# A change to a kernel

A Trainium2 kernel in Tile for eight cores. Each change is traced through the code before it is run; then its result is given, and at the end why.

## The reference

~~~python
import numpy as np
import jax
import jax.numpy as jnp
def _softmax(x, axis=-1):
    return jax.nn.softmax(x, axis=axis)
def _gelu(x):
    return jax.nn.gelu(x, approximate=True)
def _silu(x):
    return jax.nn.silu(x)
def _sigmoid(x):
    return jax.nn.sigmoid(x)
def _layernorm(x, axis=-1, eps=1e-05):
    m = jnp.mean(x, axis=axis, keepdims=True)
    v = jnp.var(x, axis=axis, keepdims=True)
    return (x - m) / jnp.sqrt(v + eps)
def _scatter_add(tgt, idx, src, axis=0):
    return tgt.at[idx].add(src)
def _segment_sum(src, seg, n):
    return jax.ops.segment_sum(src, seg, n)
kernel_name = 'mk_seq_postln_d1_jaxref_r8_f42381'
def setup_float32(seed: int=0):
    np.random.seed(seed)
    _w = jnp.asarray
    def _L0_attn_setup():
        import jax, jax.numpy as jnp
        import numpy as np
        HIDDEN = 512
        NUM_HEADS = 32
        HEAD_DIM = HIDDEN // NUM_HEADS
        def _fp8_roundtrip(x):
            return x.astype(jnp.float8_e4m3fn).astype(jnp.float32)
        key = jax.random.key(0)
        ks = jax.random.split(key, 10)
        B, S = (2, 512)
        hidden_states = jax.random.normal(ks[0], (B, S, HIDDEN), dtype=jnp.float32)
        scale = 0.02
        def lin(kw, kb):
            w = jax.random.normal(kw, (HIDDEN, HIDDEN), dtype=jnp.float32) * scale
            b = jax.random.normal(kb, (HIDDEN,), dtype=jnp.float32) * scale
            return (w, b)
        wq, bq = lin(ks[1], ks[2])
        wk, bk = lin(ks[3], ks[4])
        wv, bv = lin(ks[5], ks[6])
        wl, bl = lin(ks[7], ks[8])
        wq, bq = (_fp8_roundtrip(wq), _fp8_roundtrip(bq))
        wk, bk = (_fp8_roundtrip(wk), _fp8_roundtrip(bk))
        wv, bv = (_fp8_roundtrip(wv), _fp8_roundtrip(bv))
        return {'hidden_states': hidden_states, 'wq': wq, 'bq': bq, 'wk': wk, 'bk': bk, 'wv': wv, 'bv': bv, 'wl': wl, 'bl': bl}
    _L0_attn_in = _L0_attn_setup()
    def _L0_ffn_setup():
        import jax, jax.numpy as jnp
        import numpy as np
        NF4_CODE = jnp.array([-1.0, -0.6961928009986877, -0.5250730514526367, -0.39491748809814453, -0.28444138169288635, -0.18477343022823334, -0.09105003625154495, 0.0, 0.07958029955625534, 0.16093020141124725, 0.24611230194568634, 0.33791524171829224, 0.44070982933044434, 0.5626170039176941, 0.7229568362236023, 1.0], dtype=jnp.float32)
        BLOCKSIZE = 64
        def nf4_quant_dequant(w):
            shape = w.shape
            flat = w.reshape(-1, BLOCKSIZE)
            absmax = jnp.max(jnp.abs(flat), axis=1, keepdims=True)
            normalized = flat / jnp.where(absmax == 0, 1.0, absmax)
            bounds = (NF4_CODE[:-1] + NF4_CODE[1:]) * 0.5
            idx = jnp.searchsorted(bounds, normalized)
            return (NF4_CODE[idx] * absmax).reshape(shape)
        key = jax.random.key(0)
        k1, k2, k3, kx = jax.random.split(key, 4)
        D, H = (512, 1376)
        scale = 0.02
        w1 = jax.random.normal(k1, (H, D), jnp.float32) * scale
        w2 = jax.random.normal(k2, (H, D), jnp.float32) * scale
        w3 = jax.random.normal(k3, (D, H), jnp.float32) * scale
        x = jax.random.normal(kx, (2, 256, D), jnp.float32)
        return {'x': x, 'w1': w1, 'w2': w2, 'w3': w3}
    _L0_ffn_in = _L0_ffn_setup()
    _d = {'L0_attn_hidden_states': _L0_attn_in['hidden_states'], 'L0_attn_wq': _L0_attn_in['wq'], 'L0_attn_bq': _L0_attn_in['bq'], 'L0_attn_wk': _L0_attn_in['wk'], 'L0_attn_bk': _L0_attn_in['bk'], 'L0_attn_wv': _L0_attn_in['wv'], 'L0_attn_bv': _L0_attn_in['bv'], 'L0_attn_wl': _L0_attn_in['wl'], 'L0_attn_bl': _L0_attn_in['bl'], 'L0_ffn_w1': _L0_ffn_in['w1'], 'L0_ffn_w2': _L0_ffn_in['w2'], 'L0_ffn_w3': _L0_ffn_in['w3']}
    _x0 = _d['L0_attn_hidden_states']
    _d['L0_attn_hidden_states'] = jax.random.normal(jax.random.fold_in(jax.random.key(0), 1), (4, 512, 512), dtype=_x0.dtype)
    del _x0
    return _d
def reference_float32(L0_attn_hidden_states, L0_attn_wq, L0_attn_bq, L0_attn_wk, L0_attn_bk, L0_attn_wv, L0_attn_bv, L0_attn_wl, L0_attn_bl, L0_ffn_w1, L0_ffn_w2, L0_ffn_w3):
    def _L0_attn_ref(hidden_states, wq, bq, wk, bk, wv, bv, wl, bl):
        import jax, jax.numpy as jnp
        import numpy as np
        HIDDEN = 512
        NUM_HEADS = 32
        HEAD_DIM = HIDDEN // NUM_HEADS
        def _fp8_roundtrip(x):
            return x.astype(jnp.float8_e4m3fn).astype(jnp.float32)
        B, S, E = hidden_states.shape
        H, D = (NUM_HEADS, HEAD_DIM)
        q = (hidden_states @ wq.T + bq).reshape(B, S, H, D)
        k = (hidden_states @ wk.T + bk).reshape(B, S, H, D)
        v = (hidden_states @ wv.T + bv).reshape(B, S, H, D)
        latent = hidden_states @ wl.T + bl
        scores = jnp.einsum('bshd,bstd->bsht', q, k) / np.sqrt(D).astype(np.float32)
        probs = jax.nn.softmax(scores, axis=-1)
        context = jnp.einsum('bsht,bstd->bshd', probs, v).reshape(B, S, E)
        return context
    def _L0_ffn_ref(x, w1, w2, w3):
        import jax, jax.numpy as jnp
        import numpy as np
        NF4_CODE = jnp.array([-1.0, -0.6961928009986877, -0.5250730514526367, -0.39491748809814453, -0.28444138169288635, -0.18477343022823334, -0.09105003625154495, 0.0, 0.07958029955625534, 0.16093020141124725, 0.24611230194568634, 0.33791524171829224, 0.44070982933044434, 0.5626170039176941, 0.7229568362236023, 1.0], dtype=jnp.float32)
        BLOCKSIZE = 64
        def nf4_quant_dequant(w):
            shape = w.shape
            flat = w.reshape(-1, BLOCKSIZE)
            absmax = jnp.max(jnp.abs(flat), axis=1, keepdims=True)
            normalized = flat / jnp.where(absmax == 0, 1.0, absmax)
            bounds = (NF4_CODE[:-1] + NF4_CODE[1:]) * 0.5
            idx = jnp.searchsorted(bounds, normalized)
            return (NF4_CODE[idx] * absmax).reshape(shape)
        dq1 = nf4_quant_dequant(w1)
        dq2 = nf4_quant_dequant(w2)
        dq3 = nf4_quant_dequant(w3)
        gate = jnp.einsum('bsd,hd->bsh', x, dq1)
        up = jnp.einsum('bsd,hd->bsh', x, dq2)
        h = jax.nn.silu(gate) * up
        return jnp.einsum('bsh,dh->bsd', h, dq3)
    x = L0_attn_hidden_states
    x = _layernorm(x + _L0_attn_ref(x, L0_attn_wq, L0_attn_bq, L0_attn_wk, L0_attn_bk, L0_attn_wv, L0_attn_bv, L0_attn_wl, L0_attn_bl), axis=-1)
    x = _layernorm(x + _L0_ffn_ref(x, L0_ffn_w1, L0_ffn_w2, L0_ffn_w3), axis=-1)
    return x
_drawn_inputs = setup_float32
def setup_float32(seed=0):
    import zlib
    import numpy as np
    out = dict(_drawn_inputs(seed))
    spreads = {}
    factors = {'L0_attn_wq': 3.195,
     'L0_attn_bq': 8.0,
     'L0_attn_wk': 2.993,
     'L0_attn_bk': 8.0,
     'L0_attn_bv': 8.0}
    for name, (base, spread) in spreads.items():
        noise = np.random.default_rng([zlib.crc32(name.encode()), seed]).standard_normal(out[name].shape)
        drawn = base * np.exp(spread * noise) if base else spread * noise
        out[name] = jnp.asarray(drawn.astype(out[name].dtype))
    for name, factor in factors.items():
        out[name] = (out[name] * factor).astype(out[name].dtype)
    return out
def setup_inputs():
    return {k: jnp.asarray(v).astype(jnp.bfloat16) for k, v in setup_float32(0).items()}
def reference(**inputs):
    out = reference_float32(**{k: v.astype(jnp.float32) for k, v in inputs.items()})
    return jax.tree.map(lambda v: v.astype(jnp.bfloat16), out)
~~~

## The kernel

This version passes the check below.

~~~python
import numpy as np
from concourse import mybir
from concourse.masks import make_identity
bf = mybir.dt.bfloat16
f32 = mybir.dt.float32
i16 = mybir.dt.int16
A = mybir.AluOpType
F = mybir.ActivationFunctionType
X = mybir.AxisListType.X
NF4 = np.array([-1.0, -0.6961928009986877, -0.5250730514526367, -0.39491748809814453,
                -0.28444138169288635, -0.18477343022823334, -0.09105003625154495, 0.0,
                0.07958029955625534, 0.16093020141124725, 0.24611230194568634,
                0.33791524171829224, 0.44070982933044434, 0.5626170039176941,
                0.7229568362236023, 1.0], dtype=np.float32)
BOUNDS = (NF4[:-1] + NF4[1:]) * np.float32(0.5)
KEY = 32767.0
GROUPS = [list(range(8))]
ACT_A = (3, 7, 11)
ACT_B = (1, 4, 7, 10, 13)
def _bf16(v):
    u = np.array(v, np.float32).view(np.uint32)
    u = (u + 0x7FFF + ((u >> 16) & 1)) & 0xFFFF0000
    return float(u.astype(np.uint32).view(np.float32))
def _steps():
    out = [None] * 15
    at = 0.0
    for k in range(7, 15):
        d = _bf16(float(NF4[k + 1]) - at)
        at += d
        out[k] = (float(BOUNDS[k]) * KEY, A.is_gt, d)
    at = 0.0
    for k in range(6, -1, -1):
        d = _bf16(float(NF4[k]) - at)
        at += d
        out[k] = (float(BOUNDS[k]) * KEY, A.is_le, d)
    return out
def input_shard_spec():
    a = ("core_a", "core_b", "hbm")
    return {
        "L0_attn_hidden_states": (("core_a", "core_b"), "hbm", None),
        "L0_ffn_w1": (None, a),
        "L0_ffn_w2": (None, a),
        "L0_ffn_w3": (a, None),
    }
def kernel(tc, ins, outs):
    nc = tc.nc
    E = mybir.EngineType
    with tc.sbuf_pool(name="cst", bufs=1) as cst, tc.sbuf_pool(name="wk", bufs=2) as wk, \
            tc.sbuf_pool(name="stp", bufs=6) as stp, tc.psum_pool(name="pp", bufs=1) as pp, \
            tc.manual_schedule(engines={E.PE, E.Activation, E.DVE, E.Pool, E.SP}):
        _body(tc, ins, outs, cst, wk, stp, pp)
def _body(tc, ins, outs, cst, wk, stp, pp):
    nc = tc.nc
    V, S, P, T = nc.vector, nc.scalar, nc.gpsimd, nc.tensor
    x = ins["L0_attn_hidden_states"].rearrange("a s c -> (a s) c")
    w1, w2, w3 = ins["L0_ffn_w1"], ins["L0_ffn_w2"], ins["L0_ffn_w3"]
    out = outs[0].rearrange("a s c -> (a s) c")
    steps = _steps()
    def banks(b, n, name, dt=f32):
        return pp.tile([128, n, 512 if dt == f32 else 1024], dt, name=name, offset=2048 * b)
    warm = cst.tile([128, 512], bf, name="warm")
    V.memset(warm[:], 0.0)
    act0 = cst.tile([128, 1], f32, name="act0")
    wa = cst.tile([128, 2, 11, 64], bf, name="wa")
    for i, w in enumerate((w1, w2)):
        nc.sync.dma_start(out=wa[0:125, i, :, :], in_=w[0:1375, :].rearrange("(p t) c -> p t c", t=11))
        nc.scalar.dma_start(out=wa[125:128, i, :, :], in_=w[1375:1376, :].unsqueeze(0).broadcast_to([3, 11, 64]))
    S.activation(act0[:], warm[:, 0:1], F.Exp)
    xT = cst.tile([128, 4, 256], bf, name="xT")
    wqkvT = [cst.tile([128, 4, 512], bf, name=f"w{n}T") for n in "qkv"]
    nc.sync.dma_start_transpose(wqkvT[0][:], ins["L0_attn_wq"][:, :])
    nc.sync.dma_start_transpose(xT[:], x)
    nc.sync.dma_start_transpose(wqkvT[1][:], ins["L0_attn_wk"][:, :])
    nc.sync.dma_start_transpose(wqkvT[2][:], ins["L0_attn_wv"][:, :])
    wb = cst.tile([128, 26, 32], bf, name="wb")
    V.memset(wb[:], 0.0)
    w3f = w3.rearrange("d h -> (d h)").rearrange("(r f) -> r f", f=2752)
    wbf = wb[:].rearrange("p b c -> p (b c)")
    nc.sync.dma_start(out=wbf[0:32, 32:800], in_=w3f[:, 0:768])
    nc.sync.dma_start(out=wbf[32:64, 0:832], in_=w3f[:, 1344:2176])
    nc.sync.dma_start(out=wbf[64:96, 32:672], in_=w3f[:, 768:1408])
    nc.sync.dma_start(out=wbf[96:128, 0:640], in_=w3f[:, 2112:2752])
    xtok = cst.tile([128, 2, 512], bf, name="xtok")
    nc.sync.dma_start(out=xtok[:], in_=x.rearrange("(t p) c -> p t c", p=128))
    ident = cst.tile([128, 128], bf, name="ident")
    make_identity(nc, ident[:])
    bias = cst.tile([128, 3, 512], bf, name="bias")
    for i, n in enumerate(("q", "k", "v")):
        src = ins[f"L0_attn_b{n}"].rearrange("(a n) -> a n", a=1)
        u = (0, 64, 0)[i]
        nc.gpsimd.dma_start(out=bias[u:u + 33:32, i, :], in_=src.broadcast_to([2, 512]))
    one0 = cst.tile([128, 128], bf, name="one0")
    V.memset(one0[:], 1.0)
    nhalf = cst.tile([128, 1], f32, name="nhalf")
    V.memset(nhalf[:], -0.5)
    thr = cst.tile([128, 15], f32, name="thr")
    scaled = {}
    for k in sorted(set(ACT_A) | set(ACT_B)):
        V.memset(thr[:, k:k + 1], -steps[k][0])
        scaled[k] = cst.tile([128, 128], bf, name=f"sc{k}")
        V.tensor_scalar(scaled[k][:], ident[:], abs(steps[k][2]) * 0.5, None, op0=A.mult)
    base = {name: sum(steps[k][2] * 0.5 for k in ks) for name, ks in (("a", ACT_A), ("b", ACT_B))}
    qd = cst.tile([128, 16, 32, 2], bf, name="qd")
    kd = []
    for t in range(2):
        z = cst.tile([128, 16, 32, 2], bf, name=f"kd{t}")
        P.memset(z[:, :, 16 - 16 * t:32 - 16 * t, :].rearrange("p a d b -> p a (d b)"), 0.0)
        kd.append(z)
    v2, v2z = [], []
    for t in range(2):
        z = cst.tile([128, 32, 18], bf, name=f"v2{t}")
        P.memset(z[:, :, 16:18], 1.0)
        v2.append(z)
        v2z.append(cst.tile([128, 32, 4, 18], bf, name=f"v2z{t}"))
    P.memset(v2z[0][:].rearrange("p j c d -> p (j c d)"), 0.0)
    class Dequant:
        def __init__(self, name, keyf, width, act, matmuls, pool):
            self.name, self.keyf, self.width, self.mm, self.pool = name, keyf, width, matmuls, pool
            self.dve = [k for k in range(15) if k not in act]
            self.act = list(act)
            self.left = 15
            self.n = 0
        def _acc(self, src, eye):
            self.mm(src, eye, self.n == 0, self.n == self.left - 1)
            self.n += 1
        def step(self, n=1):
            for _ in range(n):
                k = self.dve.pop(0)
                th, op, d = steps[k]
                src = self.pool.tile([128, self.width], bf, name="step" + self.name)
                V.tensor_scalar(src[:], self.keyf, th, d, op0=op, op1=A.mult)
                self._acc(src, ident)
        def sign(self):
            k = self.act.pop(0)
            src = self.pool.tile([128, self.width], bf, name="step" + self.name)
            S.activation(src[:], self.keyf, F.Sign, bias=thr[:, k:k + 1])
            return lambda: self._acc(src, scaled[k])
    W12 = cst.tile([128, 8, 1376], bf, name="W12")
    W3T = cst.tile([128, 8, 11, 64], bf, name="W3T")
    every = cst.tile([128, 8, 2, 512], bf, name="every")
    ama = cst.tile([128, 12, 2], bf, name="ama")
    V.memset(ama[:, 11, :], 0.0)
    keya = cst.tile([128, 11, 2, 64], i16, name="keya")
    rca = cst.tile([128, 11, 2], f32, name="rca")
    for w in range(2):
        V.tensor_reduce(ama[:, 0:11, w], wa[:, w], axis=X, op=A.max, apply_absolute_value=True)
        V.tensor_scalar(rca[:, :, w], ama[:, 0:11, w], 1.2e-38, None, op0=A.max)
        V.reciprocal(rca[:, :, w], rca[:, :, w])
    for w in range(2):
        V.scalar_tensor_tensor(keya[:, :, w, :], wa[:, w], KEY, rca[:, :, w].unsqueeze(2).broadcast_to([128, 11, 64]),
                               op0=A.mult, op1=A.mult)
    xTp = cst.tile([128, 4, 2, 4, 32], bf, name="xTp")
    for n in range(4):
        P.tensor_copy(xTp[:, n], xT[:, n, :].rearrange("p (t j c) -> p t c j", t=2, c=4))
    P.memset(v2z[1][:].rearrange("p j c d -> p (j c d)"), 0.0)
    D = banks(0, 4, "Da")
    def mm_a(src, eye, start, stop):
        for j in range(4):
            n = 384 if j < 3 else 256
            for i in range(4):
                p = slice(32 * i, 32 * i + 32)
                T.matmul(D[32 * j:32 * j + 32, i, 0:n], lhsT=eye[p, p], rhs=src[p, 384 * j:384 * j + n],
                         start=start, stop=stop)
    x1s, x1T = [None, None], cst.tile([128, 2, 8, 128], bf, name="x1T")
    def layernorm(r, o):
        st = wk.tile([128, 6], f32, name="st")
        V.bn_stats(st[:], r)
        mv = wk.tile([128, 2], f32, name="mv")
        V.bn_aggr(mv[:], st[:])
        ve = wk.tile([128, 1], f32, name="ve")
        V.tensor_scalar(ve[:], mv[:, 1:2], 1e-5, None, op0=A.add)
        rs = wk.tile([128, 1], f32, name="rs")
        P.tensor_tensor(out=rs[:], in0=ve[:], in1=nhalf[:], op=A.pow)
        return lambda: V.tensor_scalar(o, r, mv[:, 0:1], rs[:], op0=A.subtract, op1=A.mult)
    qT = cst.tile([128, 32, 32], bf, name="qT")
    kz = cst.tile([128, 2, 32, 32], bf, name="kz")
    def turn(dst, src):
        V.transpose(dst.rearrange("p j h -> p (j h)").bitcast(f32).rearrange("p (j a) -> p a j", a=16),
                    src[:].rearrange("p a d b -> p (a d b)").bitcast(f32).rearrange("p (a d) -> p a d", a=16))
    def proj_bias(jobs):
        for ps, n, u in jobs:
            T.matmul(ps, lhsT=one0[u:u + 1, :], rhs=bias[u:u + 1, n, :], start=True, stop=False)
    def proj(ps, n, t):
        for c in range(4):
            l = xT[:, c, 128 * t:128 * t + 128] if n < 2 else xTp[:, c, t].rearrange("p c j -> p (c j)")
            T.matmul(ps, lhsT=l, rhs=wqkvT[n][:, c, :], start=False, stop=(c == 3))
    def evict_qk(ps, z, t):
        S.copy(z[:, :, 16 * t:16 * t + 16, :].rearrange("p a d b -> p a b d"),
               ps.rearrange("p (a b d) -> p a b d", a=16, b=2))
    def evict_v(ps, t):
        vt = wk.tile([128, 512], bf, name="vt")
        S.copy(vt[:], ps)
        return vt
    def turn_v(vt, t):
        V.transpose(v2[t][:].rearrange("p j d -> p (j d)").bitcast(f32).rearrange("p (j d) -> p d j", d=9)[:, 0:8, :],
                    vt[:].bitcast(f32).rearrange("p (t d) -> p d t", d=8))
    def spread_v(t):
        for c in range(4):
            cs = slice(32 * c, 32 * c + 32)
            P.tensor_copy(v2z[t][cs, :, c, :], v2[t][cs, :, :])
    def scores(sc):
        for m in range(8):
            for c in range(4):
                for g in range(4):
                    gs = slice(32 * g, 32 * g + 32)
                    T.matmul(sc[32 * c:32 * c + 32, g, 64 * m:64 * m + 64], lhsT=qT[gs, 4 * m + c, :],
                             rhs=kz[gs, :, 4 * m + c, :], start=(m == 0), stop=False, skip_group_check=True)
    class Attention:
        def __init__(self, t, sc):
            self.t = t
            self.sv = sc.rearrange("p g (m t s) -> p g m t s", t=2, s=32)[:, :, :, t, :]
        def rowmax(self):
            self.mx = wk.tile([128, 4, 8], bf, name="mx")
            V.tensor_reduce(self.mx[:], self.sv, axis=X, op=A.max, negate=True)
        def submax(self):
            for g in range(4):
                T.matmul(self.sv[:, g], lhsT=ident[:], rhs=self.mx[:, g, :].unsqueeze(2).broadcast_to([128, 8, 32]),
                         start=False, stop=True, skip_group_check=True)
        def exp(self):
            self.pr = wk.tile([128, 16, 32, 2], bf, name="pr")
            for b in range(2):
                S.activation(self.pr[:, :, :, b].rearrange("p (g a) t -> p g a t", g=4), self.sv[:, :, b::2, :],
                             F.Exp, scale=0.25)
        def turn_p(self):
            self.pT = wk.tile([128, 16, 32, 2], bf, name="pT")
            V.transpose(self.pT[:].rearrange("p a t b -> p (a t b)").bitcast(f32),
                        self.pr[:].rearrange("p a t b -> p (a t b)").bitcast(f32))
        def context(self, b):
            self.cx = banks(b, 2, f"cx{self.t}")
            for m in range(8):
                for g in range(4):
                    j = 8 * g + m
                    T.matmul(self.cx[32 * g:32 * g + 32, m // 4, 72 * (m % 4):72 * (m % 4) + 72],
                             lhsT=self.pT[:, j // 2, :, j % 2], rhs=v2z[self.t][:, j, :, :].rearrange("p c d -> p (c d)"),
                             start=(m % 4 == 0), stop=True, skip_group_check=True)
        def normalize(self):
            cv = self.cx[:, :, 0:288].rearrange("p e (m d) -> p e m d", d=18)
            rc = wk.tile([128, 2, 16], f32, name="rcs")
            V.reciprocal(rc[:], cv[:, :, :, 16])
            cn = wk.tile([128, 2, 16, 16], bf, name="cn")
            V.tensor_tensor(out=cn[:], in0=cv[:, :, :, 0:16],
                            in1=rc[:].unsqueeze(3).broadcast_to([128, 2, 16, 16]), op=A.mult)
            self.ct = wk.tile([128, 512], bf, name="ct")
            V.transpose(self.ct[:].bitcast(f32).rearrange("p (h d) -> p d h", d=8),
                        cn[:].rearrange("p e m d -> p (e m d)").bitcast(f32).rearrange("p (j d) -> p d j", d=8))
        def residual(self, b):
            t = self.t
            self.r = banks(b, 1, f"res{t}")[:, 0]
            T.matmul(self.r, lhsT=ident[:], rhs=xtok[:, t, :], start=True, stop=False)
            T.matmul(self.r, lhsT=ident[:], rhs=self.ct[:], start=False, stop=True)
        def norm(self):
            x1s[self.t] = cst.tile([128, 512], bf, name=f"x1{self.t}")
            self.fin = layernorm(self.r, x1s[self.t][:])
        def turn_x(self, b):
            t = self.t
            self.pt = banks(b, 1, f"ptx{t}", bf)[:, 0].rearrange("p (q k) -> p q k", q=8)
            for q in range(8):
                for u in range(2):
                    T.transpose(self.pt[64 * u:64 * u + 64, q, :], x1s[t][:, 64 * q:64 * q + 64], ident[:])
            S.copy(x1T[:, t], self.pt)
    hTs = [cst.tile([128, 11, 128], bf, name=f"hT{t}") for t in range(2)]
    HT = ((0, 4), (4, 8), (8, 11))
    def up_mm(t, n, b):
        h0, h1 = HT[n]
        gu = banks(b, 2, f"gu{t}{n}")
        for h in range(h0, h1):
            m = 128 if h < 10 else 96
            cols = slice(128 * (h - h0), 128 * (h - h0) + 128)
            for q in range(8):
                for u in range(2):
                    us = slice(64 * u, 64 * u + 64)
                    T.matmul(gu[0:m, u, cols], lhsT=W12[us, q, 128 * h:128 * h + m], rhs=x1T[us, t, q, :],
                             start=(q == 0), stop=(q == 7))
        return gu
    def up_act(t, n, gu):
        h0, h1 = HT[n]
        for a, b2, m in ((h0, h1, 128),) if h1 < 11 else ((h0, 10, 128), (10, 11, 96)):
            cs = slice(128 * (a - h0), 128 * (b2 - h0))
            sg = wk.tile([128, 512], bf, name="sg")
            S.activation(sg[0:m, cs], gu[0:m, 0, cs], F.Silu)
            V.tensor_tensor(out=hTs[t][0:m, a:b2, :].rearrange("p h k -> p (h k)"), in0=sg[0:m, cs],
                            in1=gu[0:m, 1, cs], op=A.mult)
    def down(t, b):
        po = banks(b, 1, f"po{t}")[:, 0]
        T.matmul(po, lhsT=ident[:], rhs=x1s[t][:], start=True, stop=False)
        for h in range(11):
            m = 128 if h < 10 else 96
            T.matmul(po, lhsT=hTs[t][0:m, h, :], rhs=W3T[0:m, :, h, :], start=False, stop=(h == 10))
        y = wk.tile([128, 512], bf, name="y")
        layernorm(po, y[:])()
        return y
    qa = Dequant("a", keya[:].rearrange("p t w c -> p (t w c)"), 1408, ACT_A, mm_a, stp)
    warmup = banks(7, 1, "warmup")[:, 0]
    for _ in range(16):
        T.matmul(warmup, lhsT=warm[:, 0:128], rhs=warm[:], start=True, stop=True)
    for j in range(4):
        for i in range(4):
            p = slice(32 * i, 32 * i + 32)
            T.matmul(D[32 * j:32 * j + 32, i, 384:390], lhsT=ident[p, p],
                     rhs=ama[p, 3 * j:3 * j + 3, :].rearrange("p t w -> p (t w)"), start=True, stop=True)
            if j == 3:
                T.matmul(D[96:128, i, 256:384], lhsT=warm[p, 0:32], rhs=warm[p, 0:128], start=True, stop=True)
    amx = cst.tile([128, 4, 6], bf, name="amx")
    S.copy(amx[:], D[:, :, 384:390])
    s1 = qa.sign()
    qa.step(2)
    ps = [banks(4 + i, 1, f"qk{i}")[:, 0] for i in range(4)]
    proj_bias([(ps[0], 0, 0), (ps[1], 0, 32)])
    proj(ps[0], 0, 0)
    qa.step(1)
    s1()
    proj(ps[1], 0, 1)
    evict_qk(ps[0], qd, 0)
    s2 = qa.sign()
    qa.step(3)
    evict_qk(ps[1], qd, 1)
    proj_bias([(ps[2], 1, 64), (ps[3], 1, 96)])
    proj(ps[2], 1, 0)
    s2()
    qa.step(2)
    turn(qT[:], qd)
    proj(ps[3], 1, 1)
    evict_qk(ps[2], kd[0], 0)
    s3 = qa.sign()
    qa.step(3)
    evict_qk(ps[3], kd[1], 1)
    pv = [banks(b, 1, f"v{i}")[:, 0] for i, b in enumerate((4, 2))]
    proj_bias([(pv[0], 2, 0)])
    proj(pv[0], 2, 0)
    turn(kz[:, 0], kd[0])
    qa.step(1)
    turn(kz[:, 1], kd[1])
    s3()
    vt = [evict_v(pv[0], 0)]
    sc = banks(4, 4, "sc")
    scores(sc)
    a0, a1 = Attention(0, sc), Attention(1, sc)
    with tc.collective(replica_groups=GROUPS, shared_outs=[W12[:], W3T[:], every[:]], sems=5) as cc:
        def broadcast(dst, src, n):
            inc = cc.remote_dma_broadcast_einops(dst, src, remote_sem=cc.sems[n], repeat="R p f -> S p R f")
            return lambda: cc.wait_inc(cc.sems[n], inc, acquire=[dst])
        m12 = cst.tile([128, 1408], bf, name="m12")
        dq = cst.tile([128, 4, 3, 128], bf, name="dq")
        gs = []
        for e in range(2):
            for i in (2 * e, 2 * e + 1):
                V.scalar_tensor_tensor(dq[:, i].rearrange("p t (w c) -> p (t w) c", w=2),
                                       D[:, i, 0:384].rearrange("p (b c) -> p b c", c=64), base["a"],
                                       amx[:, i, :].unsqueeze(2).broadcast_to([128, 6, 64]), op0=A.add, op1=A.mult)
            pt = banks(e, 1, f"pta{e}", bf)[:, 0, 0:768].rearrange("p (i j t q) -> p i t j q", i=2, j=4, t=3)
            for i in range(2):
                for t in range(3):
                    T.transpose(pt[:, i, t], dq[:, 2 * e + i, t, :], ident[:])
            S.copy(m12[:, 704 * e:704 * e + 704].rearrange("p (i q u) -> p i u q", i=2, u=11),
                   pt.rearrange("p i t j q -> p i j t q").rearrange("p i j t q -> p i (j t) q")[:, :, 0:11, :])
            if e == 0:
                gs.append(broadcast(W12[:, :, 0:704], m12[:, 0:704], 0))
                a0.rowmax()
            else:
                a0.submax()
                a0.exp()
        gs.append(broadcast(W12[:, :, 704:1376], m12[:, 704:1376], 1))
        for w in gs:
            w()
        proj_bias([(pv[1], 2, 32)])
        proj(pv[1], 2, 1)
        vt.append(evict_v(pv[1], 1))
        turn_v(vt[0], 0)
        spread_v(0)
        halves = cst.tile([128, 26], bf, name="halves")
        V.tensor_reduce(halves[:], wb[:], axis=X, op=A.max, apply_absolute_value=True)
        amb = cst.tile([128, 26], bf, name="amb")
        V.memset(amb[:], 0.0)
        for i in range(4):
            p = slice(32 * i, 32 * i + 32)
            o, n = (1, 12) if i % 2 == 0 else (0, 13)
            hv = halves[p, o:o + 2 * n].rearrange("p (k j) -> p k j", j=2)
            V.tensor_tensor(out=amb[p, o:o + 2 * n].rearrange("p (k j) -> p k j", j=2),
                            in0=hv[:, :, 0].unsqueeze(2).broadcast_to([32, n, 2]),
                            in1=hv[:, :, 1].unsqueeze(2).broadcast_to([32, n, 2]), op=A.max)
        rcb = cst.tile([128, 26], f32, name="rcb")
        V.tensor_scalar(rcb[:], amb[:], 1.2e-38, None, op0=A.max)
        V.reciprocal(rcb[:], rcb[:])
        amrb = cst.tile([128, 26, 32], bf, name="amrb")
        P.tensor_copy(amrb[:], amb[:].unsqueeze(2).broadcast_to([128, 26, 32]))
        turn_v(vt[1], 1)
        spread_v(1)
        keyb = cst.tile([128, 26, 32], i16, name="keyb")
        V.scalar_tensor_tensor(keyb[:], wb[:], KEY, rcb[:].unsqueeze(2).broadcast_to([128, 26, 32]),
                               op0=A.mult, op1=A.mult)
        a0.turn_p()
        a0.context(2)
        D3 = banks(0, 2, "Db")
        WIN = [(0, n) for n in range(6)] + [(1, n) for n in range(5)]
        def mm_b(src, eye, start, stop):
            for n in range(6):
                for a in range(2):
                    if (a, n) in WIN:
                        p = slice(64 * a, 64 * a + 64)
                        T.matmul(D3[:, a, 64 * n:64 * n + 64], lhsT=src[p, 32 + 128 * n:160 + 128 * n],
                                 rhs=eye[p, p], start=start and n == 0, stop=stop, skip_group_check=True)
        qb = Dequant("b", keyb[:].rearrange("p b c -> p (b c)"), 832, ACT_B, mm_b, stp)
        a1.rowmax()
        sb = qb.sign()
        a1.submax()
        a0.normalize()
        a1.exp()
        a0.residual(2)
        qb.step(1)
        sb()
        sb = qb.sign()
        a0.norm()
        a1.turn_p()
        a1.context(4)
        qb.step(1)
        sb()
        a0.fin()
        a0.turn_x(3)
        sb = qb.sign()
        a1.normalize()
        a1.residual(6)
        qb.step(1)
        sb()
        a1.norm()
        qb.step(1)
        a1.fin()
        a1.turn_x(7)
        sb = qb.sign()
        u0 = up_mm(0, 0, 2)
        qb.step(2)
        sb()
        sb = qb.sign()
        pmb = banks(4, 2, "pmb", bf)
        amTb = cst.tile([128, 11, 64], bf, name="amTb")
        amv = amrb[:].rearrange("p b c -> p (b c)")
        for n in range(6):
            for a in range(2):
                if (a, n) in WIN:
                    p = slice(64 * a, 64 * a + 64)
                    T.transpose(pmb[:, a, 64 * n:64 * n + 64], amv[p, 32 + 128 * n:160 + 128 * n], ident[p, p])
        for a, (k0, k1) in enumerate(((0, 6), (6, 11))):
            S.copy(amTb[:, k0:k1, :].rearrange("p k d -> p (k d)"), pmb[:, a, 0:64 * (k1 - k0)])
        u1 = up_mm(0, 1, 6)
        qb.step(4)
        sb()
        m3 = cst.tile([128, 11, 64], bf, name="m3")
        for a, (k0, k1) in enumerate(((0, 6), (6, 11))):
            for q in range(2):
                V.scalar_tensor_tensor(m3[:, k0:k1, q::2],
                                       D3[:, a, 0:64 * (k1 - k0)].rearrange("p (k b r) -> p b k r", b=2, r=32)[:, q], base["b"],
                                       amTb[:, k0:k1, 32 * q:32 * q + 32], op0=A.add, op1=A.mult)
        g3 = broadcast(W3T[:].rearrange("p r t d -> p r (t d)"), m3[:].rearrange("p t d -> p (t d)"), 2)
        g3()
        up_act(0, 0, u0)
        u2 = up_mm(0, 2, 4)
        up_act(0, 1, u1)
        up_act(0, 2, u2)
        u0 = up_mm(1, 0, 2)
        up_act(1, 0, u0)
        u1 = up_mm(1, 1, 6)
        y0 = down(0, 0)
        broadcast(every[:, :, 0, :], y0[:], 3)()
        up_act(1, 1, u1)
        u2 = up_mm(1, 2, 4)
        up_act(1, 2, u2)
        y1 = down(1, 1)
        broadcast(every[:, :, 1, :], y1[:], 4)()
    ov = out.rearrange("(r t p) c -> p r t c", p=128, t=2)
    for t in range(2):
        nc.sync.dma_start(out=ov[:, :, t, :], in_=every[:, :, t, :])
~~~

## The check

Each version is built for the chip and then run in the instruction-level simulator with its race detector on. The run must end, and the outputs must be finite and agree with the reference within bounds. A version can fail by a data race, a semaphore race, a deadlock, NaN or inf, wrong values, a read of memory that it has not written, or a refusal by the build. The simulator fills memory that was never written with NaN and refuses most reads of bytes that still belong to an earlier tile. Tile gives a tile its slot at its first write; tiles of one tag take their slots in the order in which the code first writes them, while other ready work may be reordered; a deadlock over slots is found when the kernel is built.

## Change 1, to the kernel above

~~~diff
--- before.py
+++ after.py
@@ -46,7 +46,7 @@
     nc = tc.nc
     E = mybir.EngineType
     with tc.sbuf_pool(name="cst", bufs=1) as cst, tc.sbuf_pool(name="wk", bufs=2) as wk, \
-            tc.sbuf_pool(name="stp", bufs=6) as stp, tc.psum_pool(name="pp", bufs=1) as pp, \
+            tc.sbuf_pool(name="stp", bufs=12) as stp, tc.psum_pool(name="pp", bufs=1) as pp, \
             tc.manual_schedule(engines={E.PE, E.Activation, E.DVE, E.Pool, E.SP}):
         _body(tc, ins, outs, cst, wk, stp, pp)
 def _body(tc, ins, outs, cst, wk, stp, pp):
@@ -84,11 +84,12 @@
     nc.sync.dma_start(out=xtok[:], in_=x.rearrange("(t p) c -> p t c", p=128))
     ident = cst.tile([128, 128], bf, name="ident")
     make_identity(nc, ident[:])
-    bias = cst.tile([128, 3, 512], bf, name="bias")
-    for i, n in enumerate(("q", "k", "v")):
+    bias = cst.tile([128, 2, 512], bf, name="bias")
+    for i, n in enumerate("qk"):
         src = ins[f"L0_attn_b{n}"].rearrange("(a n) -> a n", a=1)
-        u = (0, 64, 0)[i]
-        nc.gpsimd.dma_start(out=bias[u:u + 33:32, i, :], in_=src.broadcast_to([2, 512]))
+        nc.gpsimd.dma_start(out=bias[64 * i:64 * i + 33:32, i, :], in_=src.broadcast_to([2, 512]))
+    bv = cst.tile([128, 512], bf, name="bv")
+    nc.gpsimd.dma_start(out=bv[:], in_=ins["L0_attn_bv"].rearrange("(a n) -> a n", a=1).broadcast_to([128, 512]))
     one0 = cst.tile([128, 128], bf, name="one0")
     V.memset(one0[:], 1.0)
     nhalf = cst.tile([128, 1], f32, name="nhalf")
@@ -120,6 +121,7 @@
             self.act = list(act)
             self.left = 15
             self.n = 0
+            self.todo = []
         def _acc(self, src, eye):
             self.mm(src, eye, self.n == 0, self.n == self.left - 1)
             self.n += 1
@@ -129,12 +131,15 @@
                 th, op, d = steps[k]
                 src = self.pool.tile([128, self.width], bf, name="step" + self.name)
                 V.tensor_scalar(src[:], self.keyf, th, d, op0=op, op1=A.mult)
-                self._acc(src, ident)
+                self.todo.append((src, ident))
         def sign(self):
             k = self.act.pop(0)
             src = self.pool.tile([128, self.width], bf, name="step" + self.name)
             S.activation(src[:], self.keyf, F.Sign, bias=thr[:, k:k + 1])
-            return lambda: self._acc(src, scaled[k])
+            self.todo.append((src, scaled[k]))
+        def sum(self, n=1):
+            for _ in range(n):
+                self._acc(*self.todo.pop(0))
     W12 = cst.tile([128, 8, 1376], bf, name="W12")
     W3T = cst.tile([128, 8, 11, 64], bf, name="W3T")
     every = cst.tile([128, 8, 2, 512], bf, name="every")
@@ -183,7 +188,7 @@
     def proj(ps, n, t):
         for c in range(4):
             l = xT[:, c, 128 * t:128 * t + 128] if n < 2 else xTp[:, c, t].rearrange("p c j -> p (c j)")
-            T.matmul(ps, lhsT=l, rhs=wqkvT[n][:, c, :], start=False, stop=(c == 3))
+            T.matmul(ps, lhsT=l, rhs=wqkvT[n][:, c, :], start=(n == 2 and c == 0), stop=(c == 3))
     def evict_qk(ps, z, t):
         S.copy(z[:, :, 16 * t:16 * t + 16, :].rearrange("p a d b -> p a b d"),
                ps.rearrange("p (a b d) -> p a b d", a=16, b=2))
@@ -246,7 +251,7 @@
         def residual(self, b):
             t = self.t
             self.r = banks(b, 1, f"res{t}")[:, 0]
-            T.matmul(self.r, lhsT=ident[:], rhs=xtok[:, t, :], start=True, stop=False)
+            T.matmul(self.r, lhsT=ident[:], rhs=xb[:, t, :], start=True, stop=False)
             T.matmul(self.r, lhsT=ident[:], rhs=self.ct[:], start=False, stop=True)
         def norm(self):
             x1s[self.t] = cst.tile([128, 512], bf, name=f"x1{self.t}")
@@ -263,7 +268,7 @@
     def up_mm(t, n, b):
         h0, h1 = HT[n]
         gu = banks(b, 2, f"gu{t}{n}")
-        for h in range(h0, h1):
+        def part(h):
             m = 128 if h < 10 else 96
             cols = slice(128 * (h - h0), 128 * (h - h0) + 128)
             for q in range(8):
@@ -271,6 +276,11 @@
                     us = slice(64 * u, 64 * u + 64)
                     T.matmul(gu[0:m, u, cols], lhsT=W12[us, q, 128 * h:128 * h + m], rhs=x1T[us, t, q, :],
                              start=(q == 0), stop=(q == 7))
+        return gu, part
+    def up_all(t, n, b):
+        gu, part = up_mm(t, n, b)
+        for h in range(*HT[n]):
+            part(h)
         return gu
     def up_act(t, n, gu):
         h0, h1 = HT[n]
@@ -291,8 +301,10 @@
         return y
     qa = Dequant("a", keya[:].rearrange("p t w c -> p (t w c)"), 1408, ACT_A, mm_a, stp)
     warmup = banks(7, 1, "warmup")[:, 0]
-    for _ in range(16):
+    for _ in range(13):
         T.matmul(warmup, lhsT=warm[:, 0:128], rhs=warm[:], start=True, stop=True)
+    ps = [banks(4 + i, 1, f"qk{i}")[:, 0] for i in range(4)]
+    proj_bias([(ps[i], i // 2, 32 * i) for i in range(4)])
     for j in range(4):
         for i in range(4):
             p = slice(32 * i, 32 * i + 32)
@@ -302,47 +314,50 @@
                 T.matmul(D[96:128, i, 256:384], lhsT=warm[p, 0:32], rhs=warm[p, 0:128], start=True, stop=True)
     amx = cst.tile([128, 4, 6], bf, name="amx")
     S.copy(amx[:], D[:, :, 384:390])
-    s1 = qa.sign()
     qa.step(2)
-    ps = [banks(4 + i, 1, f"qk{i}")[:, 0] for i in range(4)]
-    proj_bias([(ps[0], 0, 0), (ps[1], 0, 32)])
+    qa.sign()
+    qa.step(3)
     proj(ps[0], 0, 0)
-    qa.step(1)
-    s1()
     proj(ps[1], 0, 1)
     evict_qk(ps[0], qd, 0)
-    s2 = qa.sign()
-    qa.step(3)
     evict_qk(ps[1], qd, 1)
-    proj_bias([(ps[2], 1, 64), (ps[3], 1, 96)])
+    qa.sum(3)
+    qa.sign()
     proj(ps[2], 1, 0)
-    s2()
-    qa.step(2)
+    qa.sum(2)
+    qa.step(1)
     turn(qT[:], qd)
     proj(ps[3], 1, 1)
     evict_qk(ps[2], kd[0], 0)
-    s3 = qa.sign()
-    qa.step(3)
     evict_qk(ps[3], kd[1], 1)
-    pv = [banks(b, 1, f"v{i}")[:, 0] for i, b in enumerate((4, 2))]
-    proj_bias([(pv[0], 2, 0)])
-    proj(pv[0], 2, 0)
+    qa.sum(3)
+    qa.step(2)
     turn(kz[:, 0], kd[0])
-    qa.step(1)
+    vt = [None, None]
+    pv0 = banks(4, 1, "v0")[:, 0]
+    proj(pv0, 2, 0)
+    vt[0] = evict_v(pv0, 0)
     turn(kz[:, 1], kd[1])
-    s3()
-    vt = [evict_v(pv[0], 0)]
+    qa.sign()
+    qa.step(2)
+    qa.sum(2)
     sc = banks(4, 4, "sc")
     scores(sc)
     a0, a1 = Attention(0, sc), Attention(1, sc)
+    turn_v(vt[0], 0)
+    a0.rowmax()
+    spread_v(0)
+    qa.step(2)
+    qa.sum(5)
+    a0.submax()
+    a0.exp()
     with tc.collective(replica_groups=GROUPS, shared_outs=[W12[:], W3T[:], every[:]], sems=5) as cc:
         def broadcast(dst, src, n):
             inc = cc.remote_dma_broadcast_einops(dst, src, remote_sem=cc.sems[n], repeat="R p f -> S p R f")
             return lambda: cc.wait_inc(cc.sems[n], inc, acquire=[dst])
         m12 = cst.tile([128, 1408], bf, name="m12")
         dq = cst.tile([128, 4, 3, 128], bf, name="dq")
-        gs = []
-        for e in range(2):
+        def dequant_a(e):
             for i in (2 * e, 2 * e + 1):
                 V.scalar_tensor_tensor(dq[:, i].rearrange("p t (w c) -> p (t w) c", w=2),
                                        D[:, i, 0:384].rearrange("p (b c) -> p b c", c=64), base["a"],
@@ -353,22 +368,32 @@
                     T.transpose(pt[:, i, t], dq[:, 2 * e + i, t, :], ident[:])
             S.copy(m12[:, 704 * e:704 * e + 704].rearrange("p (i q u) -> p i u q", i=2, u=11),
                    pt.rearrange("p i t j q -> p i j t q").rearrange("p i j t q -> p i (j t) q")[:, :, 0:11, :])
-            if e == 0:
-                gs.append(broadcast(W12[:, :, 0:704], m12[:, 0:704], 0))
-                a0.rowmax()
-            else:
-                a0.submax()
-                a0.exp()
-        gs.append(broadcast(W12[:, :, 704:1376], m12[:, 704:1376], 1))
-        for w in gs:
+            n = 704 if e == 0 else 672
+            return broadcast(W12[:, :, 704 * e:704 * e + n], m12[:, 704 * e:704 * e + n], e)
+        g = [dequant_a(0)]
+        a0.turn_p()
+        xb = cst.tile([128, 2, 512], bf, name="xb")
+        P.tensor_tensor(out=xb[:], in0=xtok[:], in1=bv[:].unsqueeze(1).broadcast_to([128, 2, 512]), op=A.add)
+        g.append(dequant_a(1))
+        for w in g:
             w()
-        proj_bias([(pv[1], 2, 32)])
-        proj(pv[1], 2, 1)
-        vt.append(evict_v(pv[1], 1))
-        turn_v(vt[0], 0)
-        spread_v(0)
+        a0.context(0)
+        pv1 = banks(2, 1, "v1")[:, 0]
+        proj(pv1, 2, 1)
+        vt[1] = evict_v(pv1, 1)
+        a1.rowmax()
+        a1.submax()
+        a1.exp()
+        a0.normalize()
+        a0.residual(0)
+        turn_v(vt[1], 1)
+        spread_v(1)
         halves = cst.tile([128, 26], bf, name="halves")
         V.tensor_reduce(halves[:], wb[:], axis=X, op=A.max, apply_absolute_value=True)
+        a0.norm()
+        a1.turn_p()
+        a0.fin()
+        a0.turn_x(1)
         amb = cst.tile([128, 26], bf, name="amb")
         V.memset(amb[:], 0.0)
         for i in range(4):
@@ -381,16 +406,12 @@
         rcb = cst.tile([128, 26], f32, name="rcb")
         V.tensor_scalar(rcb[:], amb[:], 1.2e-38, None, op0=A.max)
         V.reciprocal(rcb[:], rcb[:])
-        amrb = cst.tile([128, 26, 32], bf, name="amrb")
-        P.tensor_copy(amrb[:], amb[:].unsqueeze(2).broadcast_to([128, 26, 32]))
-        turn_v(vt[1], 1)
-        spread_v(1)
         keyb = cst.tile([128, 26, 32], i16, name="keyb")
         V.scalar_tensor_tensor(keyb[:], wb[:], KEY, rcb[:].unsqueeze(2).broadcast_to([128, 26, 32]),
                                op0=A.mult, op1=A.mult)
-        a0.turn_p()
-        a0.context(2)
-        D3 = banks(0, 2, "Db")
+        amrb = cst.tile([128, 26, 32], bf, name="amrb")
+        P.tensor_copy(amrb[:], amb[:].unsqueeze(2).broadcast_to([128, 26, 32]))
+        D3 = banks(2, 2, "Db")
         WIN = [(0, n) for n in range(6)] + [(1, n) for n in range(5)]
         def mm_b(src, eye, start, stop):
             for n in range(6):
@@ -400,37 +421,24 @@
                         T.matmul(D3[:, a, 64 * n:64 * n + 64], lhsT=src[p, 32 + 128 * n:160 + 128 * n],
                                  rhs=eye[p, p], start=start and n == 0, stop=stop, skip_group_check=True)
         qb = Dequant("b", keyb[:].rearrange("p b c -> p (b c)"), 832, ACT_B, mm_b, stp)
-        a1.rowmax()
-        sb = qb.sign()
-        a1.submax()
-        a0.normalize()
-        a1.exp()
-        a0.residual(2)
-        qb.step(1)
-        sb()
-        sb = qb.sign()
-        a0.norm()
-        a1.turn_p()
         a1.context(4)
         qb.step(1)
-        sb()
-        a0.fin()
-        a0.turn_x(3)
-        sb = qb.sign()
+        qb.sign()
+        qb.sum(2)
         a1.normalize()
-        a1.residual(6)
-        qb.step(1)
-        sb()
+        a1.residual(4)
+        qb.step(2)
+        qb.sign()
         a1.norm()
-        qb.step(1)
+        g00, up = up_mm(0, 0, 0)
+        up(0)
+        qb.sum(3)
+        qb.step(2)
         a1.fin()
-        a1.turn_x(7)
-        sb = qb.sign()
-        u0 = up_mm(0, 0, 2)
-        qb.step(2)
-        sb()
-        sb = qb.sign()
-        pmb = banks(4, 2, "pmb", bf)
+        a1.turn_x(5)
+        qb.sign()
+        up(1)
+        pmb = banks(6, 2, "pmb", bf)
         amTb = cst.tile([128, 11, 64], bf, name="amTb")
         amv = amrb[:].rearrange("p b c -> p (b c)")
         for n in range(6):
@@ -440,9 +448,15 @@
                     T.transpose(pmb[:, a, 64 * n:64 * n + 64], amv[p, 32 + 128 * n:160 + 128 * n], ident[p, p])
         for a, (k0, k1) in enumerate(((0, 6), (6, 11))):
             S.copy(amTb[:, k0:k1, :].rearrange("p k d -> p (k d)"), pmb[:, a, 0:64 * (k1 - k0)])
-        u1 = up_mm(0, 1, 6)
-        qb.step(4)
-        sb()
+        qb.sum(2)
+        up(2)
+        qb.step(2)
+        qb.sign()
+        qb.sum(3)
+        up(3)
+        qb.step(3)
+        qb.sign()
+        qb.sum(5)
         m3 = cst.tile([128, 11, 64], bf, name="m3")
         for a, (k0, k1) in enumerate(((0, 6), (6, 11))):
             for q in range(2):
@@ -451,19 +465,20 @@
                                        amTb[:, k0:k1, 32 * q:32 * q + 32], op0=A.add, op1=A.mult)
         g3 = broadcast(W3T[:].rearrange("p r t d -> p r (t d)"), m3[:].rearrange("p t d -> p (t d)"), 2)
         g3()
-        up_act(0, 0, u0)
-        u2 = up_mm(0, 2, 4)
+        up_act(0, 0, g00)
+        u1 = up_all(0, 1, 6)
         up_act(0, 1, u1)
+        u2 = up_all(0, 2, 4)
         up_act(0, 2, u2)
-        u0 = up_mm(1, 0, 2)
+        u0 = up_all(1, 0, 0)
         up_act(1, 0, u0)
-        u1 = up_mm(1, 1, 6)
-        y0 = down(0, 0)
+        u1 = up_all(1, 1, 6)
+        up_act(1, 1, u1)
+        y0 = down(0, 2)
         broadcast(every[:, :, 0, :], y0[:], 3)()
-        up_act(1, 1, u1)
-        u2 = up_mm(1, 2, 4)
+        u2 = up_all(1, 2, 4)
         up_act(1, 2, u2)
-        y1 = down(1, 1)
+        y1 = down(1, 3)
         broadcast(every[:, :, 1, :], y1[:], 4)()
     ov = out.rearrange("(r t p) c -> p r t c", p=128, t=2)
     for t in range(2):
~~~

### Trace

1. Hunks in order.
 - `stp` goes from `bufs=6` to 12 (tags `stepa`, `stepb`).
 - `bias` shrinks to `[128, 2, 512]` for q and k; new `bv` `[128, 512]` is loaded by broadcast.
 - `Dequant` queues pairs in `todo`; `sum(n)` issues their matmuls.
 - `proj` starts its own group for n == 2, with no bias matmul before it.
 - `residual` reads `xb` instead of `xtok`.
 - `up_mm` returns `gu, part`; `up_all` runs all parts.
 - Warmup drops to 13; the four q/k bias matmuls move ahead of the `D` amax matmuls.
 - The qa steps, V projection and attention of t = 0 are reordered; `dequant_a(e)` replaces the loop.
 - `xb = xtok + bv` on Pool; t = 0 takes banks 0-1, `Db` 2-3, t = 1 4-5, `pmb` 6-7.
 - qb is re-paced; the FFN tiles and `po` banks change.

2. Does the SBUF still fit? Growth is 6·(2816+1664) = 26880 B in `stp`, plus about 2 KiB net from `bv`, `xb` and the smaller `bias`. Persistent tiles: the large ones are `W12` 22016, `every` 16384, `wqkvT` 12288, `W3T` 11264, `v2z` 9216; all of `cst` comes to about 131.9 kB. `wk` is about 9.45 kB × 2 = 18.9 kB. `stp` is 33792 + 19968 = 53760 B. The total is about 204.6 kB against about 208 KiB usable, as the Trainium skill's SBUF page gives. Padding of the few small tiles adds some hundred bytes. It fits, with about 8 kB left.

3. q/k bias rows. `bias[64 * i:64 * i + 33:32, i, :]` fills partitions 0, 32 for i = 0 and 64, 96 for i = 1. `proj_bias([(ps[i], i // 2, 32 * i) ...])` reads (0, row 0), (0, row 32), (1, row 64), (1, row 96). Every row read is written. `ps[3]` sits on bank 7 with `warmup`, whose 13 matmuls precede it on PE and which nothing reads.

4. qa bookkeeping, as (written, summed): after `step(2)`, `sign`, `step(3)` it is (6, 0); `sum(3)` (6, 3); `sign` (7, 3); `sum(2)` (7, 5); `step(1)` (8, 5); `sum(3)` (8, 8); `step(2)`, `sign`, `step(2)` (13, 8); `sum(2)` (13, 10); `step(2)` (15, 10); `sum(5)` (15, 15). DVE steps total 12, signs 3, as ACT_A needs. Could slot reuse hang? At most 6 are outstanding against 12 slots, and the 13th tile reuses the first slot, summed long before. `start` falls on n = 0 and `stop` on n = 14.

5. qb: step 1 + sign, sum 2; step 2 + sign, sum 3; step 2 + sign, sum 2 (1 left); step 2 + sign, sum 3 (1 left); step 3 + sign, sum 5. DVE 10, signs 5, sums 15. It balances, and the queue never exceeds 5.

6. PSUM lifetimes early on. `v0` on bank 4 follows `evict_qk(ps[0], ...)`; `sc` on 4-7 follows `evict_v(pv0, 0)` and the other evictions. `pta0` and `pta1` on banks 0 and 1 are written after `D[:, 0]` and `D[:, 1]` are read by the e = 0 pass; the e = 1 pass reads only `D[:, 2]` and `D[:, 3]`. `a0.context(0)` comes after both `S.copy(m12...)`; `v1` on bank 2 after `D[:, 2]` was read.

7. PSUM later. `res0` on bank 0 and `ptx0` on bank 1 follow `a0.normalize()`. `Db` on 2-3 follows `evict_v(pv1, 1)`. `cx1` on 4-5 follows `a1.exp()`; `res1` on 4 and `ptx1` on 5 follow `a1.normalize()`. `g00` on 0-1 comes after `a0.fin()` and the `ptx0` copy. `pmb` on 6-7 is copied to `amTb` before `up_all(0, 1, 6)`. `po0` on 2 and `po1` on 3 follow the `m3` reads of `D3`. Interleaving `part(h)` with `sum` touches different banks, so a `start` in `gu` clears no bits of `D3`.

8. V group: with `start=(n == 2 and c == 0)` the first chunk clears the bits of its own bank and overwrites, so no stale data enters. For q and k, `start=False` adds to the earlier bias matmul, the last `start` in that bank. That flag is sound in both cases.

9. New operands: `xb` is an SBUF-only Pool add of three SBUF tiles, legal there. It is assigned before `a0.residual(0)` runs. `bv` is written in full by its DMA to 128 partitions. `turn_v(vt[0], 0)` and `spread_v(0)` still precede `a0.context(0)`, and `turn_v(vt[1], 1)` with `spread_v(1)` precede `a1.context(4)`.

10. Is it valid to take bv out of V and add it to the residual? In attention over positions each head has one bias vector for all keys and the probabilities sum to 1, so it would be. Here the reference has `scores = einsum('bshd,bstd->bsht', q, k)`, with t a head of the same token, and `context = einsum('bsht,bstd->bshd', probs, v)`. The v summed over t carries bias bv[16t + d], which varies with t. The right term is Σ_t p[h, t]·bv[16t + d]; the new code adds bv[16h + d], since `xb` adds `bv` column by column to the token's features 16h + d.

11. Could the kernel's layout nevertheless make them equal? `context` multiplies `pT` for token j by `v2z[...][:, j]`, contracting over the partitions that hold heads t. `v2` now holds V with no bias, so nothing mixes bv with the probabilities. Equality would need p to be the identity over heads, or bv the same in all heads; neither holds for the drawn data.

12. Size: `bv` has scale 0.02 and factor 8.0, so standard deviation about 0.16. For spread probabilities the mixed term is small and the difference is about 0.16 per element; for peaked ones it approaches 0.16·√2. Against x of unit variance this is an error of 15 to 20 % of the spread before the first layernorm, constant in sign per column, and it passes through the FFN and the second layernorm. bf16 rounding is well under 1 %, so bounds set for bf16 should reject it.

13. Weighing: the slot counts, bank reuse and space close on their lines, and the waits on the W12 broadcast stay ahead of the first `up(0)`. The bound of the check is not printed, but the moved bias is wrong on every schedule and finite. The forecast is that the run ends cleanly and the outputs disagree with the reference.

Verdict before the run: it gives wrong values (chance of passing: 4 in 100).

### Result

The version gave wrong values.

~~~text
AssertionError: relative error 1.744065e-01 > 2e-2
assert 0.1744065170214434 < 0.02
~~~

## Trying a fix

Step 10 found it: `xb` adds `bv` by output column, while the reference averages it over heads. The reported 1.744065e-01 against 2e-2 lies in step 12's estimate. V must carry `bv` before `context`; `evict_v` serves both token tiles without bias matmuls, and `residual` must read `xtok`.

~~~diff
--- before.py
+++ after.py
@@ -195,5 +195,5 @@
     def evict_v(ps, t):
         vt = wk.tile([128, 512], bf, name="vt")
-        S.copy(vt[:], ps)
+        V.tensor_tensor(out=vt[:], in0=ps, in1=bv[:], op=A.add)
         return vt
     def turn_v(vt, t):
@@ -252,5 +252,5 @@
             t = self.t
             self.r = banks(b, 1, f"res{t}")[:, 0]
-            T.matmul(self.r, lhsT=ident[:], rhs=xb[:, t, :], start=True, stop=False)
+            T.matmul(self.r, lhsT=ident[:], rhs=xtok[:, t, :], start=True, stop=False)
             T.matmul(self.r, lhsT=ident[:], rhs=self.ct[:], start=False, stop=True)
         def norm(self):
@@ -373,6 +373,4 @@
         g = [dequant_a(0)]
         a0.turn_p()
-        xb = cst.tile([128, 2, 512], bf, name="xb")
-        P.tensor_tensor(out=xb[:], in0=xtok[:], in1=bv[:].unsqueeze(1).broadcast_to([128, 2, 512]), op=A.add)
         g.append(dequant_a(1))
         for w in g:
~~~

`xTp` permutes tokens, which are rows of `ps`, so a column bias held on all 128 partitions fits both tiles. The add reads one PSUM operand and rounds once to bf16, as the earlier eviction did. Dropping `xb` frees 2048 bytes. The eviction moves to the Vector queue, where its producer stands earlier in the program, so no cycle arises. The remaining risk is a smaller numerical fault that the bias error hid. Chance of passing: 93 in 100.

The patched version passed the check.

The run confirms that V carrying `bv` before `context` brings the values within the bound on the new schedule; the patched version was not run on a chip. The patch cures the fault and adds no barrier; V's evictions now take their places in the Vector queue. It gives up moving `bv` past the attention and `S.copy` as V's eviction, so Vector gains one add per token tile and Pool loses the `xb` add.

## Why change 1 failed

A bias may leave a weighted sum with weights adding to 1 if it is the same along the summed axis. The reference's `bsht,bstd->bshd` sums over t, a head of the same token, and `bv` differs between heads. Before the change, `proj_bias` put `bv` into V's PSUM group, so `context` mixed it with V. A chip would compute the same wrong sum (not run), since no ordering or memory rule is involved.

The trace in hindsight. The forecast was right, by the real cause. Step 10 decided it, by reading the einsum; step 11 ruled out a layout that would cancel the difference. Two phrases are false. Step 11 calls j a token: in `context` j selects four tokens, 4j + c, one per 32-partition block of `v2z`, which leaves its conclusion intact. Step 12 says the error is "constant in sign per column": the error is bv[16h + d] − Σ_t p[h,t]·bv[16t + d], whose second term changes with the token, so the sign can change where |bv| is small. Recounted and right: about 204.6 kB of SBUF, 12 steps and 3 signs in qa, 10 and 5 in qb, at most 6 and 5 queued. The bound that step 13 left open is 2e-2.

To carry over. When a bias is moved past an attention's weighted sum, read the einsum for the axis that the softmax runs over: the weights' sum of 1 lets the bias out unchanged if it is the same along that axis, and here that axis is the heads.
